# A change to a kernel

A Trainium2 kernel in Tile for eight cores. Each change is traced through the code before it is run; then its result is given, and at the end why.

## The inputs

From the reference program:

~~~python
kernel_name = 'mk_xattn_ffn_d1_seqx_r4_5dd2bf'
~~~

The reference program's inputs, by name, type and shape, before any split over the cores:

~~~text
x: bfloat16 [4, 1024, 256]
ctx_1024: bfloat16 [4, 154, 256]
L0_xattn_Wq: bfloat16 [256, 256]
L0_xattn_bq: bfloat16 [256]
L0_xattn_Wk: bfloat16 [256, 256]
L0_xattn_bk: bfloat16 [256]
L0_xattn_Wv: bfloat16 [256, 256]
L0_xattn_bv: bfloat16 [256]
L0_xattn_Wo: bfloat16 [256, 256]
L0_xattn_bo: bfloat16 [256]
L0_ffn_router_w: bfloat16 [256, 8]
L0_ffn_router_b: bfloat16 [8]
L0_ffn_expert_up: bfloat16 [8, 1024, 256]
L0_ffn_expert_down: bfloat16 [8, 256, 1024]
~~~

## The kernel

This version passes the check below.

~~~python
from concourse import bass, mybir
from concourse.replica_groups import CoreAddress, get_dma_mask_from_physical, logical_to_physical_core_id
BF = mybir.dt.bfloat16
F32 = mybir.dt.float32
F16 = mybir.dt.float16
I32 = mybir.dt.int32
U32 = mybir.dt.uint32
ACTF = mybir.ActivationFunctionType
ALU = mybir.AluOpType
AX = mybir.AxisListType
ENG = mybir.EngineType
GROUP = [list(range(8))]
T, D, H, S, E = 512, 256, 16, 154, 8
HT = 256
NS = 512
EPS = 1e-5
CORES = ("core_a", "core_b", "hbm")
def input_shard_spec():
    return {
        "x": (("core_a", "core_b"), "hbm", None),
        "ctx_1024": (("core_a", "core_b"), None, None),
        "L0_ffn_expert_up": (None, CORES, None),
        "L0_ffn_expert_down": (None, None, CORES),
    }
def kernel(tc, ins, outs):
    nc = tc.nc
    out = outs[0]
    V, A, P, G = nc.vector, nc.scalar, nc.tensor, nc.gpsimd
    with tc.sbuf_pool(name="sb", bufs=1) as sb, tc.psum_pool(name="ps", bufs=1) as ps:
        def b1(shape, dt, name):
            return ps.tile(shape, dt, tag="b1", bufs=4, name=name)
        def b2(shape, dt, name):
            return ps.tile(shape, dt, tag="b2", bufs=2, name=name)
        wall = sb.tile([128, 4, 8, 2, 512], BF, name="wall")
        obig = sb.tile([128, 8, 4, D], BF, name="obig")
        with tc.collective(replica_groups=GROUP, shared_outs=[wall[:], obig[:]], sems=7) as cc:
            with tc.manual_schedule(engines={ENG.PE, ENG.Activation, ENG.DVE, ENG.Pool, ENG.SP}):
                body(tc, nc, ins, out, V, A, P, G, sb, b1, b2, wall, obig, cc)
def body(tc, nc, ins, out, V, A, P, G, sb, b1, b2, wall, obig, cc):
    x = sb.tile([128, 4, D], BF, name="x")
    w4 = sb.tile([128, 4, 2, D], BF, name="w4")
    ctx = sb.tile([77, 2, D], BF, name="ctx")
    up = sb.tile([128, 8, D], BF, name="up")
    dn = sb.tile([128, 8, 2, 128], BF, name="dn")
    rows = sb.tile([128, 4, D], BF, name="rows")
    rw = sb.tile([128, 2, E], BF, name="rw")
    rb = sb.tile([128, E], BF, name="rb")
    ident = sb.tile([128, 128], BF, name="ident")
    ones = sb.tile([128, 128], BF, name="ones")
    avg = sb.tile([128, 128], BF, name="avg")
    m8 = sb.tile([128, 8], BF, name="m8")
    m2 = sb.tile([128, 4], BF, name="m2")
    tri = sb.tile([128, 128], BF, name="tri")
    warm = sb.tile([128, 512], BF, name="warm")
    iota = sb.tile([128, NS], F16, name="iota")
    e8 = sb.tile([128, E], F32, name="e8")
    cmin = sb.tile([1, 2, E], F32, name="cmin")
    epst = sb.tile([128, 1], F32, name="epst")
    nhalf = sb.tile([128, 2], F32, name="nhalf")
    econst = sb.tile([128, 1], F32, name="econst")
    cT = sb.tile([128, 2, S], BF, name="cT")
    ct4 = sb.tile([128, 2, 4, 32], BF, name="ct4")
    kT = sb.tile([128, 2, 160], BF, name="kT")
    va = sb.tile([128, H, 17], BF, name="va")
    vt = sb.tile([128, 4, 4, 17], BF, name="vt")
    yes = [sb.tile([128, 2, HT], BF, name="ye%d" % i) for i in range(2)]
    xgs = [sb.tile([128, 2, 768], BF, name="xg%d" % h) for h in range(2)]
    xv = ins["x"][0].rearrange("(n p) d -> p n d", p=128)
    upv = ins["L0_ffn_expert_up"].rearrange("e p d -> p e d")
    dnv = ins["L0_ffn_expert_down"].rearrange("e (p t) f -> p e t f", t=2)
    def load_w(eng, i, nm):
        eng.dma_start(out=w4[:, i], in_=ins["L0_xattn_" + nm].rearrange("(t p) d -> p t d", p=128))
    V.memset(rb[:], 0.0)
    nc.sync.dma_start(out=x[:, 0:2], in_=xv[:, 0:2])
    nc.scalar.dma_start(out=ctx[:], in_=ins["ctx_1024"][0].rearrange("(p t) d -> p t d", t=2))
    load_w(nc.scalar, 0, "Wk")
    load_w(nc.sync, 2, "Wq")
    nc.sync.dma_start(out=up[:, 0:4], in_=upv[:, 0:4])
    nc.sync.dma_start(out=dn[:, 0:4], in_=dnv[:, 0:4])
    load_w(nc.sync, 1, "Wv")
    nc.sync.dma_start(out=x[:, 2:4], in_=xv[:, 2:4])
    nc.sync.dma_start(out=up[:, 4:8], in_=upv[:, 4:8])
    nc.sync.dma_start(out=dn[:, 4:8], in_=dnv[:, 4:8])
    load_w(nc.sync, 3, "Wo")
    nc.sync.dma_start(out=rw[:], in_=ins["L0_ffn_router_w"].rearrange("(t p) e -> p t e", p=128))
    nc.sync.dma_start(out=rb[0:1], in_=ins["L0_ffn_router_b"].rearrange("(o d) -> o d", o=1))
    A.preload_act_table_set("natural_log_exp_and_others")
    V.memset(rows[:], 0.0)
    V.memset(ones[:], 1.0)
    V.memset(avg[:], 1.0 / 128)
    V.memset(warm[:], 0.0)
    V.memset(ident[:], 1.0)
    V.memset(m8[:], 1.0)
    V.memset(m2[:], 1.0)
    V.memset(tri[:], 1.0)
    V.memset(epst[:], EPS)
    V.memset(nhalf[:], -0.5)
    V.memset(econst[:], 2.718281828459045)
    V.memset(cmin[:, 0], 1.0)
    V.memset(cmin[:, 1], 0.0)
    V.memset(kT[:], 0.0)
    V.memset(ct4[:], 0.0)
    V.memset(va[:, :, 16:17], 1.0)
    for i, nm in ((1, "bk"), (0, "bq"), (2, "bv"), (3, "bo")):
        G.dma_start(out=rows[0:1, i], in_=ins["L0_xattn_" + nm].rearrange("(o d) -> o d", o=1))
        if i == 0:
            G.affine_select(out=ident[:], in_=ident[:], compare_op=ALU.is_equal, fill=0.0, base=0,
                            pattern=[[-1, 128]], channel_multiplier=1)
    G.affine_select(out=m8[:], in_=m8[:], compare_op=ALU.is_ge, fill=0.0, base=0,
                    pattern=[[-16, 8]], channel_multiplier=1)
    G.affine_select(out=m8[:], in_=m8[:], compare_op=ALU.is_ge, fill=0.0, base=15,
                    pattern=[[16, 8]], channel_multiplier=-1)
    G.affine_select(out=m2[:], in_=m2[:], compare_op=ALU.is_ge, fill=0.0, base=0,
                    pattern=[[-32, 4]], channel_multiplier=1)
    G.affine_select(out=m2[:], in_=m2[:], compare_op=ALU.is_ge, fill=0.0, base=25,
                    pattern=[[32, 4]], channel_multiplier=-1)
    G.affine_select(out=tri[:], in_=tri[:], compare_op=ALU.is_gt, fill=0.0, base=0,
                    pattern=[[1, 128]], channel_multiplier=-1)
    G.iota(iota[:], pattern=[[1, NS]], base=0, channel_multiplier=0, allow_small_or_imprecise_dtypes=True)
    G.iota(e8[:], pattern=[[1, E]], base=0, channel_multiplier=0, allow_small_or_imprecise_dtypes=True)
    G.tensor_copy(out=vt[:, :, :, 16], in_=m2[:, None, :].to_broadcast([128, 4, 4]))
    def pads():
        for tl in xgs:
            G.memset(tl[:, :, NS:768], 0.0)
        for tl in yes:
            G.memset(tl[:], 0.0)
    wT = sb.tile([128, 4, 2, D], BF, name="wT")
    bcol = sb.tile([128, 4], F32, name="bcol")
    bob = sb.tile([128, 2, 128], BF, name="bob")
    km = sb.tile([128, 2, 8, 128], BF, name="km")
    kt = sb.tile([128, 2, 8, 32], BF, name="kt")
    xT = sb.tile([128, 4, 2, 128], BF, name="xT")
    qT = sb.tile([128, 2, T], BF, name="qT")
    x1 = sb.tile([128, 4, D], F32, name="x1")
    xb = sb.tile([128, 4, D], BF, name="xb")
    lg = sb.tile([128, 4, E], F32, name="lg")
    ob = sb.tile([128, 4, D], BF, name="ob")
    wmine = sb.tile([128, 4, 2, 512], BF, name="wmine")
    hs = [{"ks": (2 * h, 2 * h + 1), "h": h} for h in range(2)]
    def tl(h, shape, dt, nm):
        t_ = sb.tile(shape, dt, name="%s%d" % (nm, h))
        hs[h][nm] = t_
        return t_
    def weight_T(i, copy, ps=b1):
        pt = ps([128, 2, D], BF, "pt")
        for di in range(2):
            for do in range(2):
                P.transpose(pt[:, di, do * 128:(do + 1) * 128], w4[:, i, do, di * 128:(di + 1) * 128], ident[:])
        copy(out=wT[:, i], in_=pt[:])
    def bias_cols(i, dst, copy=V.tensor_copy, wide=None):
        pb = b1([128, 2], F32, "pb")
        for t in range(2):
            P.matmul(pb[:, t:t + 1], lhsT=rows[:, i, t * 128:(t + 1) * 128], rhs=ones[:, 0:1], start=True, stop=True)
        copy(out=dst, in_=pb[:, :, None].to_broadcast([128, 2, wide]) if wide else pb[:])
    def ln_stats(h, src, nm):
        st, mv = tl(h, [128, 2, 6], F32, nm + "st"), tl(h, [128, 2, 2], F32, nm)
        for i, k in enumerate(hs[h]["ks"]):
            V.bn_stats(out=st[:, i], in_=src[:, k])
        for i in range(2):
            V.bn_aggr(out=mv[:, i], in_=st[:, i])
    def rstd1(h):
        rs = tl(h, [128, 2], F32, "rs1")
        if h == 0:
            A.activation(out=rs[:], in_=hs[h]["l1"][:, :, 1], func=ACTF.Ln, bias=epst[:])
            A.activation(out=rs[:], in_=rs[:], func=ACTF.Exp, scale=-0.5)
        else:
            G.tensor_scalar(out=rs[:], in0=hs[h]["l1"][:, :, 1], scalar1=EPS, scalar2=None, op0=ALU.add)
            G.tensor_tensor(out=rs[:], in0=rs[:], in1=nhalf[:], op=ALU.pow)
    def normal(h, eng, src, dst, mv, rs):
        for i, k in enumerate(hs[h]["ks"]):
            eng.tensor_scalar(out=dst[:, k], in0=src[:, k], scalar1=mv[:, i, 0:1], scalar2=rs[:, i:i + 1],
                              op0=ALU.subtract, op1=ALU.mult)
    xn = sb.tile([128, 4, D], BF, name="xn")
    def xn_T(h, copy):
        xnT = tl(h, [128, 2, HT], BF, "xnT")
        pt = b1([128, 2, HT], BF, "pt")
        for i, k in enumerate(hs[h]["ks"]):
            for d in range(2):
                P.transpose(pt[:, d, i * 128:(i + 1) * 128], xn[:, k, d * 128:(d + 1) * 128], ident[:])
        copy(out=xnT[:], in_=pt[:])
    def q_mm(h):
        pq = hs[h]["pq"] = b1([128, 2, HT], F32, "pq")
        for t in range(2):
            for d in range(2):
                P.matmul(pq[:, t], lhsT=wT[:, 2, d, t * 128:(t + 1) * 128], rhs=hs[h]["xnT"][:, d],
                         start=d == 0, stop=d == 1)
    def q_out(h, t, act):
        qs = slice(h * HT, (h + 1) * HT)
        pq = hs[h]["pq"][:, t]
        if act:
            A.activation(out=qT[:, t, qs], in_=pq, func=ACTF.Identity, bias=bcol[:, t:t + 1])
        else:
            V.tensor_scalar(out=qT[:, t, qs], in0=pq, scalar1=bcol[:, t:t + 1], scalar2=None, op0=ALU.add)
    def mask_keys(eng, t, g):
        hsl = slice(4 * g, 4 * g + 4)
        eng.tensor_tensor(out=km[:, t, hsl], in0=kT[:, t, None, 0:128].to_broadcast([128, 4, 128]),
                          in1=m8[:, hsl, None].to_broadcast([128, 4, 128]), op=ALU.mult)
    def mask_tail(eng, t):
        eng.tensor_tensor(out=kt[:, t], in0=kT[:, t, None, 128:160].to_broadcast([128, 8, 32]),
                          in1=m8[:, :, None].to_broadcast([128, 8, 32]), op=ALU.mult)
    def chunk_T(c, copy, ps=b1):
        pt = ps([128, 2, 512], BF, "pt")
        for j in range(2):
            e = 2 * c + j
            for b in range(2):
                P.transpose(pt[:, j, b * 128:(b + 1) * 128], up[:, e, b * 128:(b + 1) * 128], ident[:])
                P.transpose(pt[:, j, 256 + b * 128:384 + b * 128], dn[:, e, b], ident[:])
        hs[0]["chunk"] = pt
        if copy:
            chunk_out(c, copy)
    def chunk_out(c, copy):
        copy(out=wmine[:, c], in_=hs[0]["chunk"][:])
    def chunk_send(c):
        inc = cc.remote_dma_broadcast_einops(
            wall[:, c].rearrange("p r e f -> p r (e f)"), wmine[:, c].rearrange("p e f -> p (e f)"),
            remote_sem=cc.sems[c], repeat="R p f -> S p R f")
        cc.wait_inc(cc.sems[c], inc, acquire=[wall[:, c]])
    def raw_T(h, copy):
        pt = b1([128, 2, 2, 128], BF, "pt")
        for i in range(2):
            for d in range(2):
                P.transpose(pt[:, i, d], x[:, 2 * h + i, d * 128:(d + 1) * 128], ident[:])
        copy(out=xT[:, 2 * h:2 * h + 2], in_=pt[:])
    def values():
        pv = b1([128, 2, D], F32, "pv")
        for i in range(2):
            for d in range(2):
                P.matmul(pv[:, i], lhsT=cT[:, d, 0:128] if i == 0 else ct4[:, d].rearrange("p a b -> p (a b)"),
                         rhs=wT[:, 1, d], start=d == 0, stop=False)
            P.matmul(pv[:, i], lhsT=ones[:], rhs=rows[:, 2], start=False, stop=True)
        V.tensor_copy(out=va[:, :, 0:16], in_=pv[:, 0].rearrange("p (h d) -> p h d", h=H))
        V.tensor_tensor(out=vt[:, :, :, 0:16], in0=pv[:, 1].rearrange("p (g h d) -> p g h d", g=4, h=4),
                        in1=m2[:, None, :, None].to_broadcast([128, 4, 4, 16]), op=ALU.mult)
    def score_pre(h):
        hs[h]["psc"] = b2([128, 4, HT], F32, "psc")
        return hs[h]["psc"][:, 0:2].rearrange("p a b -> p (a b)")
    def score(h, u, now=True):
        psc = hs[h].pop("psc", None) or b2([128, 4, HT], F32, "psc")
        for j in range(4):
            if u < 4:
                t = u // 2
                lhsT = km[:, t, (4 * u + j) % 8]
            else:
                t = j // 2
                lhsT = kt[:, t, 4 * (j % 2):4 * (j % 2) + 4].rearrange("p a b -> p (a b)")
            P.matmul(psc[:, j], lhsT=lhsT, rhs=qT[:, t, h * HT:(h + 1) * HT], start=True, stop=True)
        hs[h]["psc", u] = psc
        if now:
            score_exp(h, u)
    def score_exp(h, u):
        psc = hs[h]["psc", u]
        pe = sb.tile([128, 4, HT], BF, tag="pe", bufs=5, name="pe")
        A.activation(out=pe[:], in_=psc[:], func=ACTF.Exp, scale=0.25)
        hs[h]["pe", u] = pe
    def attend(h, u, pavs=None, lhs=None, tiles=(0, 1)):
        if "pav" not in hs[h]:
            hs[h]["pav"] = [b1([128, H, 17], F32, "pav%d" % k) for k in range(2)]
        for k in range(2):
            for j in range(4):
                if u < 4:
                    o, rhs = hs[h]["pav"][k][:, 4 * u + j, :], va[:, 4 * u + j, :]
                else:
                    o, rhs = hs[h]["pav"][k][:, 4 * j:4 * j + 4, :], vt[:, j]
                P.matmul(o, lhsT=hs[h]["pe", u][:, j, k * 128:(k + 1) * 128], rhs=rhs, start=u == 0 and j == 0,
                         stop=(u == 4 and j == 3), skip_group_check=True)
    def norm_sums(h, k):
        if k == 0:
            tl(h, [128, 2, H], F32, "rl")
        V.reciprocal(out=hs[h]["rl"][:, k], in_=hs[h]["pav"][k][:, :, 16])
    def sum_check(h):
        rc, ok = tl(h, [128, 2, H], F32, "rc"), tl(h, [128, 2, H], BF, "ok")
        V.tensor_scalar(out=rc[:], in0=hs[h]["rl"][:], scalar1=1e-20, scalar2=1e20, op0=ALU.max, op1=ALU.min)
        V.tensor_tensor(out=ok[:], in0=rc[:], in1=hs[h]["rl"][:], op=ALU.is_equal)
    def sum_flag(h):
        pf = b1([128, 2 * H], F32, "pf")
        P.matmul(pf[:], lhsT=ones[:], rhs=hs[h]["ok"][:].rearrange("p k h -> p (k h)"), start=True, stop=True)
        fl = tl(h, [1, 1], I32, "fl")
        with nc.allow_low_precision(reason="a count of at most 4096 is exact"):
            V.tensor_reduce(out=fl[:], in_=pf[0:1], axis=AX.X, op=ALU.add)
    def unless_safe(h, gelu):
        good = nc.values_load(hs[h]["fl"][:], engines=[ENG.PE, ENG.Activation, ENG.DVE], min_val=0,
                              max_val=256 * H, skip_runtime_bounds_check_because="a count of at most 4096 rows")
        with tc.If(good < 256 * H, preferred_fallthrough_block=False):
            if gelu:
                A.preload_act_table_set("natural_log_exp_and_others")
            for i in range(2):
                attend_max(h, i)
                post_pre(h, i)
                post_mm(h, i)
            for i in range(2):
                post_stats(h, i)
            post_aggr(h)
            A.activation(out=hs[h]["rs2"][:], in_=hs[h]["l2"][:, :, 1], func=ACTF.Ln, bias=epst[:])
            A.activation(out=hs[h]["rs2"][:], in_=hs[h]["rs2"][:], func=ACTF.Exp, scale=-0.5)
            post_copy(h, V.tensor_copy)
            if gelu:
                A.preload_act_table_set("gelu_and_others")
    def attend_max(h, i):
        tok = slice((2 * h + i) * 128, (2 * h + i + 1) * 128)
        for c in range(2):
            for g in range(2):
                pm = b1([128, 4, 128], F32, "pm")
                P.matmul(pm[:], lhsT=qT[:, c, tok], rhs=km[:, c, 4 * g:4 * g + 4], start=True, stop=True)
                A.copy(out=sm[:, 4 * g:4 * g + 4, 0:128], in_=pm[:])
            pm = b1([128, 8, 32], F32, "pm")
            P.matmul(pm[:], lhsT=qT[:, c, tok], rhs=kt[:, c], start=True, stop=True)
            A.copy(out=sm[:, :, 128:S], in_=pm[:, :, 0:26])
            V.tensor_reduce(out=mx[:], in_=sm[:], axis=AX.X, op=ALU.max)
            V.tensor_tensor(out=sm[:], in0=sm[:], in1=mx[:, :, None].to_broadcast([128, 8, S]), op=ALU.subtract)
            V.memset(et[:], 0.0)
            A.activation(out=em[:], in_=sm[:, :, 0:128], func=ACTF.Exp, scale=0.25)
            A.activation(out=et[:, :, 0:26], in_=sm[:, :, 128:S], func=ACTF.Exp, scale=0.25)
            pT = b1([128, 8, 128], BF, "pm")
            for j in range(8):
                P.transpose(pT[:, j], em[:, j], ident[:])
            V.tensor_copy(out=eT[:, 0:8], in_=pT[:])
            pT = b1([128, 2, 128], BF, "pm")
            for j in range(2):
                P.transpose(pT[:, j], et[:, 4 * j:4 * j + 4].rearrange("p a b -> p (a b)"), ident[:])
            V.tensor_copy(out=eT[:, 8:10], in_=pT[:])
            pa = b1([128, 8, 17], F32, "pm")
            for j in range(8):
                P.matmul(pa[:, j], lhsT=eT[:, j], rhs=va[:, 8 * c + j], start=j == 0, stop=False, skip_group_check=True)
            for j in range(2):
                P.matmul(pa[:, 4 * j:4 * j + 4], lhsT=eT[:, 8 + j], rhs=vt[:, 2 * c + j], start=False, stop=j == 1,
                         skip_group_check=True)
            V.reciprocal(out=mx[:], in_=pa[:, :, 16])
            V.tensor_tensor(out=hs[h]["ao"][:, i, 8 * c:8 * c + 8], in0=pa[:, :, 0:16],
                            in1=mx[:, :, None].to_broadcast([128, 8, 16]), op=ALU.mult)
        av = hs[h]["ao"][:, i].rearrange("p h d -> p (h d)")
        pT = b1([128, 2, 128], BF, "pm")
        for d in range(2):
            P.transpose(pT[:, d], av[:, d * 128:(d + 1) * 128], ident[:])
        V.tensor_copy(out=hs[h]["aT"][:, i], in_=pT[:])
    sm = sb.tile([128, 8, S], F32, name="sm")
    mx = sb.tile([128, 8], F32, name="mx")
    em = sb.tile([128, 8, 128], BF, name="em")
    et = sb.tile([128, 8, 32], BF, name="et")
    eT = sb.tile([128, 10, 128], BF, name="eT")
    def attn_out(h, k):
        if k == 0:
            tl(h, [128, 2, H, 16], BF, "ao")
        V.tensor_tensor(out=hs[h]["ao"][:, k], in0=hs[h]["pav"][k][:, :, 0:16],
                        in1=hs[h]["rl"][:, k, :, None].to_broadcast([128, H, 16]), op=ALU.mult)
    def attn_T(h, i, copy, ps=b1):
        pt = ps([128, 2, 128], BF, "pt")
        if i == 0:
            tl(h, [128, 2, 2, 128], BF, "aT")
        av = hs[h]["ao"][:, i].rearrange("p h d -> p (h d)")
        for d in range(2):
            P.transpose(pt[:, d], av[:, d * 128:(d + 1) * 128], ident[:])
        copy(out=hs[h]["aT"][:, i], in_=pt[:])
    rw2 = sb.tile([128, 2, 2, E], BF, name="rw2")
    mw2 = sb.tile([128, 3, 2, E], BF, name="mw2")
    rbb = sb.tile([128, E], F32, name="rbb")
    def split(dst, src, shape, nm):
        hi32 = sb.tile(shape, F32, name=nm)
        G.tensor_copy(out=dst[0], in_=src)
        G.tensor_copy(out=hi32[:], in_=dst[0])
        G.tensor_tensor(out=dst[1], in0=src, in1=hi32[:], op=ALU.subtract)
    def router_weights1():
        pr = b1([128, 2, E], F32, "pr")
        for d in range(2):
            P.matmul(pr[:, 0], lhsT=ones[:], rhs=rw[:, d], start=d == 0, stop=d == 1)
        P.matmul(pr[:, 1], lhsT=ones[:], rhs=rb[:], start=True, stop=True)
        rwc = sb.tile([128, 2, E], F32, name="rwc")
        for d in range(2):
            V.scalar_tensor_tensor(out=rwc[:, d], in0=pr[:, 0], scalar=-1.0 / D, in1=rw[:, d],
                                   op0=ALU.mult, op1=ALU.add)
        V.tensor_copy(out=rbb[:], in_=pr[:, 1])
        split((rw2[:, :, 0], rw2[:, :, 1]), rwc[:], [128, 2, E], "rwh")
    def router_weights2():
        pr = b1([128, 3, E], F32, "pr")
        for i in range(2):
            for o in range(2):
                for w in range(2):
                    P.matmul(pr[:, i], lhsT=w4[:, 3, o, i * 128:(i + 1) * 128], rhs=rw2[:, o, w],
                             start=o + w == 0, stop=o + w == 2)
        for o in range(2):
            for w in range(2):
                P.matmul(pr[:, 2], lhsT=bob[:, o], rhs=rw2[:, o, w], start=o + w == 0, stop=o + w == 2)
        mw = sb.tile([128, 3, E], F32, name="mw")
        A.copy(out=mw[:], in_=pr[:])
        split((mw2[:, :, 0], mw2[:, :, 1]), mw[:], [128, 3, E], "mwh")
    def post_pre(h, i):
        if ("po", i) not in hs[h]:
            hs[h]["po", i] = b1([128, D], F32, "po")
        po = hs[h]["po", i]
        P.matmul(po[:], lhsT=ones[:], rhs=rows[:, 3], start=True, stop=False)
        P.matmul(po[:], lhsT=ident[:], rhs=x[:, 2 * h + i], start=False, stop=False)
    def post_mm(h, i):
        po = hs[h]["po", i]
        for d in range(2):
            P.matmul(po[:], lhsT=hs[h]["aT"][:, i, d], rhs=wT[:, 3, d], start=False, stop=d == 1)
    def post_stats(h, i):
        if "l2" not in hs[h]:
            tl(h, [128, 2, 6], F32, "l2st")
            tl(h, [128, 2, 2], F32, "l2")
        V.bn_stats(out=hs[h]["l2st"][:, i], in_=hs[h]["po", i][:])
    def post_aggr(h):
        for i in range(2):
            V.bn_aggr(out=hs[h]["l2"][:, i], in_=hs[h]["l2st"][:, i])
    def post_copy(h, copy):
        for i in range(2):
            copy(out=x1[:, 2 * h + i], in_=hs[h]["po", i][:])
    def post_logits(h):
        if "pl" not in hs[h]:
            hs[h]["pl"] = b1([128, 2, E], F32, "pl")
        pl = hs[h]["pl"]
        for i, k in enumerate(hs[h]["ks"]):
            ops = [(avg[:], mw2[:, 2, w]) for w in range(2)]
            ops += [(xT[:, k, d], rw2[:, d, w]) for d in range(2) for w in range(2)]
            ops += [(hs[h]["aT"][:, i, d], mw2[:, d, w]) for d in range(2) for w in range(2)]
            for n, (l, r) in enumerate(ops):
                P.matmul(pl[:, i], lhsT=l, rhs=r, start=n == 0, stop=n == len(ops) - 1)
    def rstd2(h):
        mv, ve, rs = hs[h]["l2"], tl(h, [128, 2], F32, "ve"), tl(h, [128, 2], F32, "rs2")
        V.tensor_scalar(out=ve[:], in0=mv[:, :, 1], scalar1=EPS, scalar2=None, op0=ALU.add)
        G.tensor_tensor(out=rs[:], in0=ve[:], in1=nhalf[:], op=ALU.pow)
    def normal2(h):
        if h == 0:
            normal(h, G, x1, xb, hs[h]["l2"], hs[h]["rs2"])
            return
        mv, rs, nb = hs[h]["l2"], hs[h]["rs2"], tl(h, [128, 2], F32, "nb")
        V.scalar_tensor_tensor(out=nb[:], in0=mv[:, :, 0], scalar=-1.0, in1=rs[:], op0=ALU.mult, op1=ALU.mult)
        for i, k in enumerate(hs[h]["ks"]):
            A.activation(out=xb[:, k], in_=x1[:, k], func=ACTF.Identity, bias=nb[:, i:i + 1], scale=rs[:, i:i + 1])
    def route(h):
        for i, k in enumerate(hs[h]["ks"]):
            V.scalar_tensor_tensor(out=lg[:, k], in0=hs[h]["pl"][:, i], scalar=hs[h]["rs2"][:, i:i + 1], in1=rbb[:],
                                   op0=ALU.mult, op1=ALU.add)
        srt, idx = tl(h, [128, 2, 8], F32, "srt"), tl(h, [128, 2, 8], U32, "idx")
        for i, k in enumerate(hs[h]["ks"]):
            V.max(out=srt[:, i], in_=lg[:, k])
        for i, k in enumerate(hs[h]["ks"]):
            V.max_index(out=idx[:, i], in_max=srt[:, i], in_values=lg[:, k])
        idf = tl(h, [128, 2, 2], F32, "idf")
        V.tensor_copy(out=idf[:], in_=idx[:, :, 0:2])
        cm = tl(h, [128, 2, 2, 2, E], F32, "cm")
        for w, op in enumerate((ALU.is_equal, ALU.is_gt)):
            V.tensor_tensor(out=cm[:, w], in0=e8[:, None, None, :].to_broadcast([128, 2, 2, E]),
                            in1=idf[:, :, :, None].to_broadcast([128, 2, 2, E]), op=op)
        mk = tl(h, [128, 2, 2, E], BF, "mk")
        V.tensor_tensor(out=mk[:].rearrange("p k w e -> p w k e"), in0=cm[:, :, :, 0], in1=cm[:, :, :, 1], op=ALU.add)
    def route_mm(h):
        mk = hs[h]["mk"]
        pp = hs[h]["pp"] = b1([128, 4, E], F32, "pp")
        P.matmul(pp[:, 2:4], lhsT=ones[:], rhs=mk[:, 0], start=True, stop=False)
        P.matmul(pp[:, 2:4], lhsT=ones[:], rhs=mk[:, 1], start=False, stop=True)
        for k in range(2):
            P.matmul(pp[:, k], lhsT=tri[:], rhs=mk[:, k, 0], start=True, stop=False)
            if k:
                P.matmul(pp[:, k], lhsT=ones[:], rhs=mk[:, 0, 0], start=False, stop=False)
            for k2 in range(2):
                P.matmul(pp[:, k], lhsT=ones[:], rhs=mk[:, k2, 1], start=False, stop=k2 == 1)
    def slots(h):
        pp, cm = hs[h]["pp"], hs[h]["cm"]
        cnt = tl(h, [1, 2, E], I32, "cnt")
        V.tensor_tensor(out=cnt[:], in0=pp[0:1, 2:4], in1=cmin[:], op=ALU.max)
        sp, sl = tl(h, [128, 2, 2, E], F32, "sp"), tl(h, [128, 2, 2], F32, "sl")
        V.tensor_tensor(out=sp[:], in0=cm[:, 0], in1=pp[:, 0:2, None, :].to_broadcast([128, 2, 2, E]), op=ALU.mult)
        V.tensor_reduce(out=sl[:], in_=sp[:], axis=AX.X, op=ALU.add)
    def one_hots(h, b):
        oh = tl(h, [128, 2, 2, 256], BF, "oh%d" % b)
        for k in range(2):
            for j in range(2):
                V.tensor_scalar(out=oh[:, k, j], in0=iota[:, b * 256:(b + 1) * 256],
                                scalar1=hs[h]["sl"][:, k, j:j + 1], scalar2=None, op0=ALU.is_equal)
    def fill(tile_, n):
        for _ in range(n):
            P.matmul(tile_, lhsT=warm[:, 0:128], rhs=warm[:], start=True, stop=True)
    def gather_pre(h, b, nfill=0):
        pg = hs[h]["pg", b] = b1([128, 2, 256], F32, "pg")
        fill(pg[:].rearrange("p a b -> p (a b)"), nfill)
    def gather(h, b, copy):
        pg = hs[h]["pg", b]
        for d in range(2):
            for i, k in enumerate(hs[h]["ks"]):
                for j in range(2):
                    P.matmul(pg[:, d], lhsT=xb[:, k, d * 128:(d + 1) * 128],
                             rhs=hs[h]["oh%d" % b][:, i, j], start=i + j == 0, stop=i + j == 2)
        bs = slice(b * 256, (b + 1) * 256)
        copy(out=xgs[h][:, :, bs], in_=pg[:])
    def choice_exp(h):
        ex, srt = tl(h, [128, 2, 8], F32, "ex"), hs[h]["srt"]
        G.tensor_tensor(out=ex[:], in0=srt[:], in1=srt[:, :, 0:1].to_broadcast([128, 2, 8]), op=ALU.subtract)
        if h == 0:
            A.activation(out=ex[:], in_=ex[:], func=ACTF.Exp)
            return
        G.tensor_tensor(out=ex[:], in0=econst[:, None, :].to_broadcast([128, 2, 8]), in1=ex[:], op=ALU.pow)
    def choice_weights(h):
        ex, w1, dg = hs[h]["ex"], tl(h, [128, 2], F32, "w1"), tl(h, [128, 2, 128], BF, "dg")
        V.tensor_reduce(out=w1[:], in_=ex[:], axis=AX.X, op=ALU.add)
        V.reciprocal(out=w1[:], in_=w1[:])
        for k in range(2):
            V.tensor_scalar(out=dg[:, k], in0=ident[:], scalar1=ex[:, k, 1:2], scalar2=None, op0=ALU.mult)
        tl(h, [128, 4, HT], BF, "ow")
    def slot_weights(h, b, copy):
        pw = b1([128, 2, HT], F32, "pw")
        for b2_ in range(2):
            bs = slice(b2_ * 128, (b2_ + 1) * 128)
            for k in range(2):
                o = pw[:, b2_, k * 128:(k + 1) * 128]
                P.matmul(o, lhsT=hs[h]["oh%d" % b][:, k, 0, bs], rhs=ident[:], start=True, stop=False)
                P.matmul(o, lhsT=hs[h]["oh%d" % b][:, k, 1, bs], rhs=hs[h]["dg"][:, k], start=False, stop=True)
        copy(out=hs[h]["ow"][:, 2 * b:2 * b + 2], in_=pw[:])
    why = "counts and offsets of at most 512 one-hot slots"
    def load4(h, w, engine, q):
        _, v = nc.values_load_multi_w_load_instructions(
            hs[h]["cnt"][:, w, 4 * q:4 * q + 4], engines=[engine], min_val=1 - w, max_val=HT * (1 + w),
            skip_runtime_bounds_check_because=why)
        return list(v)
    def shapes(h, eng, kind, key, pattern):
        regs = [eng.shape_register(8 * h + e) for e in range(E)]
        for q in range(2):
            n = load4(h, 0, kind, q)
            eng.move_shape(regs[4 * q:4 * q + 4], [[(1, i)] + pattern for i in n])
        hs[h][key] = regs
    def sizes_pe(h):
        shapes(h, P, ENG.PE, "rp", [])
    def sizes_act(h):
        shapes(h, A, ENG.Activation, "ra", [(HT, 4)])
    def sizes_dve(h):
        shapes(h, V, ENG.DVE, "rv", [(HT, 2)])
        hs[h]["offv"] = load4(h, 1, ENG.DVE, 0) + load4(h, 1, ENG.DVE, 1)
        tl(h, [128, 2, 768], BF, "yT")
    def sizes_pool(h):
        hs[h]["offg"] = load4(h, 1, ENG.Pool, 0) + load4(h, 1, ENG.Pool, 1)
    def fetch(h, e):
        if e == 0:
            hs[h]["xe", 0] = xgs[h][:, :, 0:HT]
            return
        xe = sb.tile([128, 2, HT], BF, tag="xe", bufs=4, name="xe")
        G.tensor_copy(out=xe[:], in_=xgs[h][:, :, bass.ds(hs[h]["offg"][e], HT)])
        hs[h]["xe", e] = xe
    def up_(h, e):
        hh = sb.tile([128, 8, HT], BF, tag="hh", bufs=2, name="hh")
        hs[h]["hh", e] = hh
        rp, ra, xe = hs[h]["rp"][e], hs[h]["ra"][e], hs[h]["xe", e]
        for g in range(2):
            ph = b2([128, 4, HT], F32, "ph")
            for r in range(4):
                for d in range(2):
                    P.matmul(ph[:, r].shape_from_register(rp),
                             lhsT=wall[:, e // 2, 4 * g + r, e % 2, d * 128:(d + 1) * 128],
                             rhs=xe[:, d].shape_from_register(rp), start=d == 0, stop=d == 1)
            A.activation(out=hh[:, 4 * g:4 * g + 4].shape_from_register(ra), in_=ph[:].shape_from_register(ra),
                         func=ACTF.Gelu)
    def down_(h, e):
        rp, rv, hh = hs[h]["rp"][e], hs[h]["rv"][e], hs[h]["hh", e]
        py = b1([128, 2, HT], F32, "py")
        for t in range(2):
            for r in range(8):
                P.matmul(py[:, t].shape_from_register(rp),
                         lhsT=wall[:, e // 2, r, e % 2, 256 + t * 128:384 + t * 128],
                         rhs=hh[:, r].shape_from_register(rp), start=r == 0, stop=r == 7)
        ye = yes[e % 2]
        V.tensor_copy(out=ye[:].shape_from_register(rv), in_=py[:].shape_from_register(rv))
        V.tensor_copy(out=hs[h]["yT"][:, :, bass.ds(hs[h]["offv"][e], HT)], in_=ye[:])
    def combine_T(h):
        ys = tl(h, [128, 4, D], BF, "ys")
        yv = ys[:].rearrange("p b (q t) -> p b t q", t=2)
        for g in range(2):
            pt = b1([128, 2, 2, 128], BF, "pt")
            for b in range(2):
                for d in range(2):
                    P.transpose(pt[:, b, d], hs[h]["yT"][:, d, (2 * g + b) * 128:(2 * g + b + 1) * 128], ident[:])
            (V.tensor_copy, A.copy)[g](out=yv[:, 2 * g:2 * g + 2], in_=pt[:])
    def combine_mm(h):
        ys = hs[h]["ys"]
        for i in range(2):
            k = 2 * h + i
            pz = b1([128, D], F32, "pz")
            for b in range(4):
                P.matmul(pz[:], lhsT=hs[h]["ow"][:, b, i * 128:(i + 1) * 128], rhs=ys[:, b], start=b == 0, stop=b == 3)
            V.scalar_tensor_tensor(out=ob[:, k], in0=pz[:], scalar=hs[h]["w1"][:, i:i + 1], in1=x1[:, k],
                                   op0=ALU.mult, op1=ALU.add)
    ov = out.rearrange("b (g k p) d -> p (b g) k d", g=2, p=128)
    def send(ks, sem):
        inc = cc.remote_dma_broadcast_einops(
            obig[:, :, ks].rearrange("p r k d -> p r (k d)"), ob[:, ks].rearrange("p k d -> p (k d)"),
            remote_sem=sem, repeat="R p f -> S p R f")
        cc.wait_inc(sem, inc, acquire=[obig[:, :, ks]])
        for k in range(ks.start, ks.stop):
            nc.sync.dma_start(out=ov[:, :, k], in_=obig[:, :, k])
    def send_root(pieces):
        def phys(arm, r):
            return logical_to_physical_core_id(arm.logical - arm.logical % 8 + r, arm.node_id_4)
        for arm in tc.SwitchCoreId([ENG.Pool, ENG.SP], n=256):
            rank, root = arm.logical % 8, phys(arm, 0)
            if rank:
                to = CoreAddress.from_physical(root)
                for k, sem in pieces:
                    cc.remote_dma(obig[:, rank, k], ob[:, k], remote_sem=sem, pid=to.pnc, routing_id=to.rid,
                                  dma_engine_mask=get_dma_mask_from_physical(phys(arm, rank), root))
            else:
                inc = sum(get_dma_mask_from_physical(phys(arm, r), root).bit_count() for r in range(1, 8))
                for k, sem in pieces:
                    cc.wait_inc(sem, inc, acquire=[obig[:, 1:8, k]])
                    nc.sync.dma_start(out=ov[:, 0, k], in_=ob[:, k])
                    nc.sync.dma_start(out=ov[:, 1:8, k], in_=obig[:, 1:8, k])
    wu = b1([128, 512], F32, "wu")
    fill(wu[:], 5)
    ln_stats(0, x, "l1")
    rstd1(0)
    pt = b1([128, 2, 2, 80], BF, "pt")
    for d in range(2):
        for t in range(2):
            P.transpose(pt[:, d, t, 0:77], ctx[:, t, d * 128:(d + 1) * 128], ident[0:77, 0:77])
    V.tensor_copy(out=cT[:].rearrange("p d (t k) -> p d t k", t=2), in_=pt[:, :, :, 0:77])
    G.tensor_copy(out=ct4[:, :, :, 0:26], in_=cT[:, :, None, 128:154].to_broadcast([128, 2, 4, 26]))
    raw_T(0, A.copy)
    weight_T(0, A.copy)
    normal(0, V, x, xn, hs[0]["l1"], hs[0]["rs1"])
    weight_T(2, V.tensor_copy)
    xn_T(0, V.tensor_copy)
    bias_cols(1, bcol[:, 2:4])
    pks = []
    for t in range(2):
        pk = b1([128, S], F32, "pk")
        pks.append(pk)
        for d in range(2):
            P.matmul(pk[:], lhsT=wT[:, 0, d, t * 128:(t + 1) * 128], rhs=cT[:, d], start=d == 0, stop=d == 1)
    V.tensor_scalar(out=kT[:, 0, 0:S], in0=pks[0][:], scalar1=bcol[:, 2:3], scalar2=None, op0=ALU.add)
    A.activation(out=kT[:, 1, 0:S], in_=pks[1][:], func=ACTF.Identity, bias=bcol[:, 3:4])
    bias_cols(0, bcol[:, 0:2])
    q_mm(0)
    mask_keys(V, 0, 0)
    q_out(0, 0, True)
    mask_keys(G, 1, 0)
    mask_keys(V, 0, 1)
    sc = score_pre(0)
    fill(sc, 2)
    score(0, 0)
    q_out(0, 1, False)
    weight_T(1, V.tensor_copy)
    score(0, 1)
    chunk_T(0, V.tensor_copy)
    mask_keys(G, 1, 1)
    mask_tail(G, 1)
    mask_tail(G, 0)
    chunk_send(0)
    ln_stats(1, x, "l1")
    score(0, 2)
    values()
    rstd1(1)
    score(0, 3)
    score(0, 4)
    router_weights1()
    bias_cols(3, bob[:], A.copy, 128)
    chunk_T(1, V.tensor_copy)
    chunk_send(1)
    pads()
    normal(1, V, x, xn, hs[1]["l1"], hs[1]["rs1"])
    attend(0, 0)
    attend(0, 1)
    attend(0, 2)
    attend(0, 3)
    weight_T(3, A.copy, b2)
    attend(0, 4)
    xn_T(1, A.copy)
    for k in range(2):
        norm_sums(0, k)
        attn_out(0, k)
    attn_T(0, 0, V.tensor_copy, b2)
    post_pre(0, 0)
    q_mm(1)
    attn_T(0, 1, V.tensor_copy, b2)
    q_out(1, 0, True)
    q_out(1, 1, True)
    sum_check(0)
    router_weights2()
    post_mm(0, 0)
    post_stats(0, 0)
    post_pre(0, 1)
    post_mm(0, 1)
    sum_flag(0)
    post_stats(0, 1)
    post_copy(0, A.copy)
    score(1, 0, False)
    post_aggr(0)
    rstd2(0)
    unless_safe(0, False)
    post_logits(0)
    score_exp(1, 0)
    normal2(0)
    score(1, 1)
    attend(1, 0)
    score(1, 2)
    chunk_T(2, None)
    route(0)
    chunk_out(2, V.tensor_copy)
    chunk_send(2)
    attend(1, 1)
    score(1, 3)
    route_mm(0)
    slots(0)
    one_hots(0, 0)
    attend(1, 2)
    choice_exp(0)
    score(1, 4)
    A.preload_act_table_set("gelu_and_others")
    attend(1, 3)
    sizes_act(0)
    sizes_pool(0)
    one_hots(0, 1)
    gather_pre(0, 0)
    gather(0, 0, V.tensor_copy)
    sizes_pe(0)
    gather_pre(0, 1)
    gather(0, 1, A.copy)
    attend(1, 4)
    for e in range(5):
        fetch(0, e)
    sizes_dve(0)
    for k in range(2):
        norm_sums(1, k)
        attn_out(1, k)
    sum_check(1)
    order = [(0, e) for e in range(8)] + [(1, e) for e in range(8)]
    def after(n):
        if n == 0:
            chunk_T(3, V.tensor_copy)
            chunk_send(3)
            raw_T(1, A.copy)
        if n == 1:
            sum_flag(1)
            attn_T(1, 0, V.tensor_copy)
            attn_T(1, 1, V.tensor_copy)
            for i in range(2):
                post_pre(1, i)
            fetch(0, 5)
        if n == 2:
            for i in range(2):
                post_mm(1, i)
                post_stats(1, i)
            post_aggr(1)
            rstd2(1)
            post_copy(1, V.tensor_copy)
            fetch(0, 6)
        if n == 3:
            unless_safe(1, True)
            post_logits(1)
            fetch(0, 7)
            route(1)
        if n == 4:
            normal2(1)
            route_mm(1)
            slots(1)
            one_hots(1, 0)
            one_hots(1, 1)
            choice_exp(1)
        if n == 6:
            gather_pre(1, 0)
            gather(1, 0, A.copy)
            gather_pre(1, 1)
            gather(1, 1, V.tensor_copy)
        if n == 7:
            sizes_pe(1)
            sizes_act(1)
            sizes_pool(1)
            sizes_dve(1)
            for e in range(4):
                fetch(1, e)
            choice_weights(0)
        if n == 8:
            slot_weights(0, 0, V.tensor_copy)
            slot_weights(0, 1, A.copy)
            fetch(1, 4)
        if n == 9:
            combine_T(0)
            fetch(1, 5)
        if n == 10:
            combine_mm(0)
            send(slice(0, 2), cc.sems[4])
            fetch(1, 6)
            choice_weights(1)
        if n == 11:
            slot_weights(1, 0, V.tensor_copy)
            fetch(1, 7)
        if n == 12:
            slot_weights(1, 1, V.tensor_copy)
    for n in range(len(order) + 1):
        if n < len(order):
            up_(*order[n])
        if n:
            down_(*order[n - 1])
        after(n)
    combine_T(1)
    combine_mm(1)
    send_root(((2, cc.sems[5]), (3, cc.sems[6])))
~~~

## The check

Each version is built for the chip and then run in the instruction-level simulator with its race detector on. The run must end, and the outputs must be finite and agree with the reference within bounds. A version can fail by a data race, a semaphore race, a deadlock, NaN or inf, wrong values, a read of memory that it has not written, or a refusal by the build. The simulator fills memory that was never written with NaN and refuses most reads of bytes that still belong to an earlier tile. Tile gives a tile its slot at its first write; tiles of one tag take their slots in the order in which the code first writes them, while other ready work may be reordered; a deadlock over slots is found when the kernel is built.

## Change 1, to the kernel above

~~~diff
--- before.py
+++ after.py
@@ -56,6 +56,7 @@
     e8 = sb.tile([128, E], F32, name="e8")
     cmin = sb.tile([1, 2, E], F32, name="cmin")
     epst = sb.tile([128, 1], F32, name="epst")
+    shift = sb.tile([128, 1], F32, name="shift")
     nhalf = sb.tile([128, 2], F32, name="nhalf")
     econst = sb.tile([128, 1], F32, name="econst")
     cT = sb.tile([128, 2, S], BF, name="cT")
@@ -94,6 +95,7 @@
     V.memset(m2[:], 1.0)
     V.memset(tri[:], 1.0)
     V.memset(epst[:], EPS)
+    V.memset(shift[:], -30.0)
     V.memset(nhalf[:], -0.5)
     V.memset(econst[:], 2.718281828459045)
     V.memset(cmin[:, 0], 1.0)
@@ -250,7 +252,7 @@
     def score_exp(h, u):
         psc = hs[h]["psc", u]
         pe = sb.tile([128, 4, HT], BF, tag="pe", bufs=5, name="pe")
-        A.activation(out=pe[:], in_=psc[:], func=ACTF.Exp, scale=0.25)
+        A.activation(out=pe[:], in_=psc[:], func=ACTF.Exp, bias=shift[:], scale=0.25)
         hs[h]["pe", u] = pe
     def attend(h, u, pavs=None, lhs=None, tiles=(0, 1)):
         if "pav" not in hs[h]:
@@ -269,7 +271,7 @@
         V.reciprocal(out=hs[h]["rl"][:, k], in_=hs[h]["pav"][k][:, :, 16])
     def sum_check(h):
         rc, ok = tl(h, [128, 2, H], F32, "rc"), tl(h, [128, 2, H], BF, "ok")
-        V.tensor_scalar(out=rc[:], in0=hs[h]["rl"][:], scalar1=1e-20, scalar2=1e20, op0=ALU.max, op1=ALU.min)
+        V.tensor_scalar(out=rc[:], in0=hs[h]["rl"][:], scalar1=1e-20, scalar2=1e30, op0=ALU.max, op1=ALU.min)
         V.tensor_tensor(out=ok[:], in0=rc[:], in1=hs[h]["rl"][:], op=ALU.is_equal)
     def sum_flag(h):
         pf = b1([128, 2 * H], F32, "pf")
@@ -546,17 +548,22 @@
                              rhs=xe[:, d].shape_from_register(rp), start=d == 0, stop=d == 1)
             A.activation(out=hh[:, 4 * g:4 * g + 4].shape_from_register(ra), in_=ph[:].shape_from_register(ra),
                          func=ACTF.Gelu)
-    def down_(h, e):
-        rp, rv, hh = hs[h]["rp"][e], hs[h]["rv"][e], hs[h]["hh", e]
-        py = b1([128, 2, HT], F32, "py")
+    def down_mm(h, e, last=False):
+        rp, hh = hs[h]["rp"][e], hs[h]["hh", e]
+        py = hs[h]["py", e] = b1([128, 2, HT], F32, "py")
         for t in range(2):
+            if last:
+                P.matmul(py[:, t], lhsT=warm[:, 0:128], rhs=warm[:, 0:HT], start=True, stop=False, skip_group_check=True)
             for r in range(8):
                 P.matmul(py[:, t].shape_from_register(rp),
                          lhsT=wall[:, e // 2, r, e % 2, 256 + t * 128:384 + t * 128],
-                         rhs=hh[:, r].shape_from_register(rp), start=r == 0, stop=r == 7)
-        ye = yes[e % 2]
-        V.tensor_copy(out=ye[:].shape_from_register(rv), in_=py[:].shape_from_register(rv))
-        V.tensor_copy(out=hs[h]["yT"][:, :, bass.ds(hs[h]["offv"][e], HT)], in_=ye[:])
+                         rhs=hh[:, r].shape_from_register(rp), start=r == 0 and not last, stop=r == 7,
+                         skip_group_check=last)
+    def down_out(h, e, last=False):
+        rv, ye, py = hs[h]["rv"][e], yes[e % 2], hs[h]["py", e]
+        if not last:
+            V.tensor_copy(out=ye[:].shape_from_register(rv), in_=py[:].shape_from_register(rv))
+        V.tensor_copy(out=hs[h]["yT"][:, :, bass.ds(hs[h]["offv"][e], HT)], in_=py[:] if last else ye[:])
     def combine_T(h):
         ys = tl(h, [128, 4, D], BF, "ys")
         yv = ys[:].rearrange("p b (q t) -> p b t q", t=2)
@@ -596,8 +603,9 @@
             else:
                 inc = sum(get_dma_mask_from_physical(phys(arm, r), root).bit_count() for r in range(1, 8))
                 for k, sem in pieces:
+                    nc.sync.dma_start(out=ov[:, 0, k], in_=ob[:, k])
+                for k, sem in pieces:
                     cc.wait_inc(sem, inc, acquire=[obig[:, 1:8, k]])
-                    nc.sync.dma_start(out=ov[:, 0, k], in_=ob[:, k])
                     nc.sync.dma_start(out=ov[:, 1:8, k], in_=obig[:, 1:8, k])
     wu = b1([128, 512], F32, "wu")
     fill(wu[:], 5)
@@ -712,15 +720,15 @@
     attend(1, 4)
     for e in range(5):
         fetch(0, e)
-    sizes_dve(0)
     for k in range(2):
         norm_sums(1, k)
         attn_out(1, k)
     sum_check(1)
+    sizes_dve(0)
     order = [(0, e) for e in range(8)] + [(1, e) for e in range(8)]
     def after(n):
         if n == 0:
-            chunk_T(3, V.tensor_copy)
+            chunk_T(3, A.copy)
             chunk_send(3)
             raw_T(1, A.copy)
         if n == 1:
@@ -736,10 +744,9 @@
                 post_stats(1, i)
             post_aggr(1)
             rstd2(1)
-            post_copy(1, V.tensor_copy)
+            post_copy(1, A.copy)
             fetch(0, 6)
         if n == 3:
-            unless_safe(1, True)
             post_logits(1)
             fetch(0, 7)
             route(1)
@@ -749,24 +756,25 @@
             slots(1)
             one_hots(1, 0)
             one_hots(1, 1)
-            choice_exp(1)
+        if n == 5:
+            sizes_act(1)
+            sizes_dve(1)
+            choice_weights(0)
         if n == 6:
+            sizes_pe(1)
+            sizes_pool(1)
             gather_pre(1, 0)
             gather(1, 0, A.copy)
             gather_pre(1, 1)
             gather(1, 1, V.tensor_copy)
         if n == 7:
-            sizes_pe(1)
-            sizes_act(1)
-            sizes_pool(1)
-            sizes_dve(1)
             for e in range(4):
                 fetch(1, e)
-            choice_weights(0)
         if n == 8:
             slot_weights(0, 0, V.tensor_copy)
             slot_weights(0, 1, A.copy)
             fetch(1, 4)
+            choice_exp(1)
         if n == 9:
             combine_T(0)
             fetch(1, 5)
@@ -784,8 +792,13 @@
         if n < len(order):
             up_(*order[n])
         if n:
-            down_(*order[n - 1])
+            down_mm(*order[n - 1], n == len(order))
+        if n == 3:
+            unless_safe(1, True)
+        if n:
+            down_out(*order[n - 1], n == len(order))
         after(n)
+    fill(b1([128, 512], F32, "wu")[:], 3)
     combine_T(1)
     combine_mm(1)
     send_root(((2, cc.sems[5]), (3, cc.sems[6])))
~~~

### Trace

1. The diff in order.
- `shift`: a new [128,1] F32 tile, memset to -30.0 on DVE.
- `score_exp`: `bias=shift[:]` added to the Exp into `pe`.
- `sum_check`: upper clamp 1e20 becomes 1e30.
- `down_` splits into `down_mm` (PE, tag `b1` tile `py`) and `down_out` (DVE). The last expert gets a zero matmul first and skips `ye`.
- `send_root`: both root copies of `ob` go ahead of both waits.
- `sizes_dve(0)` moves after `sum_check(1)`.
- `chunk_T(3)` and `post_copy(1)` move from DVE to ACT.
- `unless_safe(1, True)` moves between `down_mm` and `down_out` at n == 3.
- `sizes_act/dve(1)` and `choice_weights(0)` go to n == 5, `sizes_pe/pool(1)` to n == 6, `choice_exp(1)` to n == 8.
- A three-matmul `fill` into a new `b1` tile comes before `combine_T(1)`.

2. `shift` is written by `V.memset(shift[:], -30.0)` in the prologue, ahead of any score. The ScalarE page of the Trainium skill gives `func(scale * in + bias)`, with bias allowed as a [128,1] operand, so ACT computes exp(0.25s - 30). The factor e^-30, about 9.4e-14, is common to numerator and sum.

3. Do the numbers survive? For scores near zero, 154 keys give a sum near 1.4e-11 and a reciprocal near 7e10. BF16 has an eight-bit exponent, so 1e-13 is normal there. `attn_out` multiplies `pav` by `rl`, cancelling the factor. Padded tail keys get e^-30, but `vt` values for them are masked through `m2`, including column 16, as before.

4. Does the guard still fit? `rl` below 1e30 means a sum above 1e-30; 1e-20 still bounds a sum at 1e20. With 1e20 kept, the ordinary 7e10 would fit too; 1e30 leaves more room for low scores. Outside it, `ok` is 0 and `attend_max` recomputes with its own maximum and no shift. Finite ordinary rows give 256·16 = 4096 and skip the block.

5. `down_mm`, ordinary trip: e = 0 writes `py[:, t]` with the same flags as before, and `down_out` reads the same `py` from `hs[h]["py", e]`. At n = 1 and n = 8 they sit back to back, h and e both from `order[n - 1]`. Names `rp`, `hh`, `rv` are each fetched in the half that uses them.

6. Last trip, n = 16, h = 1, e = 7. `py` is 2·256·4 = 2048 B, one bank. For t = 0 the zero matmul with `start=True` clears the bank's bits, writes zeros to 256 columns and sets their bits; the eight register-shaped matmuls then add to their first n columns. For t = 1 another `start=True` clears the bits of the whole bank.

7. Does that second clear damage t = 0? The PSUM page says `first_mm` clears bits and not data, and t = 0 has no further matmul. Its sums stay, and all 512 columns have been written before DVE reads `py[:]`. `warm` is zero since the prologue, so the product is 0. The ordinary path relies on the same clear between its two halves.

8. The last copy writes `yT[:, :, off:off+256]` from F32 PSUM to BF16 SBUF, one PSUM input, legal on DVE. The offset is at most 512, so the end is at most 768, the tile's width. Columns past the count become zero instead of old `ye` content. Counts of two choices per 256 tokens total 512, so columns 0..511 are all covered.

9. `unless_safe(1)` now runs while `py` of (0,2) is open. Tag `b1` has four slots. Count at n = 3: `po` 0 and `po` 1 are live, because the block rewrites them; `py` (0,2) is live; `py` (0,1) was read at n = 2. The `pf` and two `pt` tiles of n = 1 are finished. One slot is free.

10. Is one slot enough inside the block, or does PE wait for ever? Each `pm` is written by PE, copied by `A.copy`, and only then is the next `pm` written. Each `pT` is drained by `V.tensor_copy`; `pa` is drained by reciprocal and multiply before the next `pT` or `pm`. `post_pre` finds `("po", i)` present and takes no slot. Never are two new `b1` tiles needed together, so the chain advances with one. No instruction in the block waits for `down_out`; after the block DVE reads `py`.

11. After the block `post_logits(1)` takes `pl`. Free by then are the block's slot and the two `po` slots. `route_mm` `pp` at n = 4 comes alongside `py`, still within four. `gather_pre` at n = 6 needs two `pg`, each drained.

12. `post_copy(1, A.copy)` reads the `po` banks after `post_stats` on DVE; Tile orders accesses to one bank by two engines. `x1` is next written in the If by DVE and read by `normal2(1)`, both tracked. `A.copy` under the Gelu table is harmless: copy is in every set. The same goes for `chunk_T(3, A.copy)`: `wmine[:, 3]` is complete before `chunk_send(3)` reads it, and that send needs no arrival on semaphore 3, so no cross-core cycle appears. First use of chunk 3 is e = 6.

13. Size loads: `slots(1)` writes `cnt` at n = 4; the loads at n = 5 and 6 follow. Shape registers for h = 1 are 8..15, separate from 0..7 still in use by experts 5..7. DVE then has offsets 5, 6, 7 of h = 0 and eight new ones, eleven held values; before, it held one plus eight at that point. The register limit is not in the Trainium skill; a few more live values are no evident overflow. Pool's first-half offsets end with `fetch(0, 7)` at n = 3. `yT` for h = 1 is created in `sizes_dve(1)`, first used at n = 9.

14. `choice_exp(1)` at n = 8 precedes `choice_weights(1)` at n = 10; its `srt` comes from `route(1)` at n = 3. `choice_weights(0)` at n = 5 reads `ex` from before the loop and creates `ow` before n = 8. `sizes_dve(0)` still precedes the first `down_mm`/`down_out` at n = 1.

15. `send_root`: the removed line travels to a loop of its own. `ob[:, 2]` and `ob[:, 3]` are both written by `combine_mm(1)` and read under Tile's tracking; the wait never protected `ob`, only `obig[:, 1:8, k]`, whose read still follows its own wait. Semaphore totals are unchanged.

16. The final `fill` writes a full-bank `b1` tile that nobody reads, exactly as the opening `wu` does. Every earlier `b1` tile has its readers issued, the last `py` in `down_out`, so a slot frees.

17. No fault was found. The riskiest new place is the If block with `py` held, leaving one `b1` slot; it closes on `A.copy(out=sm[...], in_=pm[:])` and the other drains that free each tile before the next. The accumulate-on-zero bank is second, closed by `start=True` on the zero matmul. The version is expected to pass.

Verdict before the run: it passes the check (chance of passing: 82 in 100).

### Result

The version deadlocked.

~~~text
concourse.bass_interp.DeadlockException: Deadlock detected!
Tile pm_1232 (needed by I-1230, BassTileConditionalBlock from kernel.py::285) is waiting for a slot of tag 'b1' of pool 'ps' (bufs=4); only 3 of that tag's slots are held (by po_1121, po_1124, py_1208), but this control-flow block can't start until as many are free as its body uses.
If the tiles on a line above must be live at the same time, raise bufs= for their tag or give some of them another tag.
Core 0, ins I-1421, InstTensorCopy from kernel.py::565 deadlocked waiting for instruction I-1230, BassTileConditionalBlock from kernel.py::285 to start in instruction I-1421
Core 0, ins I-1422, InstTensorCopy from kernel.py::566 deadlocked waiting for instruction I-1421, InstTensorCopy from kernel.py::565 to complete in instruction I-1422
Core 0, ins I-1424, InstMatmult from kernel.py::417 deadlocked waiting for instruction I-1230, BassTileConditionalBlock from kernel.py::285 to start in instruction I-1424
Core 0, ins I-1424, InstMatmult from kernel.py::417 deadlocked waiting for instruction I-1405, InstMatmult from kernel.py::335 to start in instruction I-1424
Core 0, ins I-1425, InstMatmult from kernel.py::417 deadlocked waiting for instruction I-1424, InstMatmult from kernel.py::417 to start in instruction I-1425
Core 0, ins I-1425, InstMatmult from kernel.py::417 deadlocked waiting for instruction I-1405, InstMatmult from kernel.py::335 to start in instruction I-1425
Core 0, ins I-1426, InstMatmult from kernel.py::417 deadlocked waiting for instruction I-1425, InstMatmult from kernel.py::417 to start in instruction I-1426
Core 0, ins I-1427, InstMatmult from kernel.py::417 deadlocked waiting for instruction I-1
~~~

## Trying a fix

The message says that the conditional block I-1230 cannot start until tag b1 has as many free slots as its body uses. po_1121, po_1124 and py_1208 hold three of four. The two po tiles must stay, since the block rewrites them. py_1208 is likely the tile that down_mm(0, 2) wrote just before unless_safe(1, True); it is freed only by down_out, placed behind the block, where the DVE copy I-1421 waits for I-1230. So the block waits for a slot whose release waits for the block. Step 10 counted slots tile by tile, but a block claims its whole need at entry. The tail is cut. A repair can release py before entry. Putting down_out ahead of unless_safe does that and restores the two free slots of the passing kernel; unless_safe(0, False) already enters without a py.

~~~diff
--- before.py
+++ after.py
@@ -794,8 +794,8 @@
         if n:
             down_mm(*order[n - 1], n == len(order))
+        if n:
+            down_out(*order[n - 1], n == len(order))
         if n == 3:
             unless_safe(1, True)
-        if n:
-            down_out(*order[n - 1], n == len(order))
         after(n)
     fill(b1([128, 512], F32, "wu")[:], 3)
~~~

At n == 3 the DVE copy out of py now precedes the block, so only the two po tiles hold b1 slots at entry, as in the passing kernel. The patch adds no tile. Faults hidden so far remain possible: DVE now carries eleven offsets after n == 5 where nine were held before, and the last expert adds register-shaped matmuls onto a zeroed bank. Neither shows a definite fault, so passing is likely. Chance of passing: 85 in 100.

The patched version passed the check.

The run confirms that the build gets past the block with `down_out` ahead of `unless_safe(1, True)`, and that the rest of the change passes; the patched version was not run on a chip. The patch cures the fault for the check. It gives up keeping `py` open across the block, with its DVE copies behind the branch. Placing `unless_safe(1, True)` ahead of `down_mm` would also leave that slot free at entry.

## Why change 1 failed

The rule comes from the message: a control-flow block "can't start until as many are free as its body uses". With one of the four `b1` slots free, the block was refused, so its body needs more than one. Before the change, `down_` wrote and drained `py` ahead of the block; only the two `po` tiles were then held, and two free slots suffice, as the passing runs show.

On a chip. The build stops while the instructions are being ordered, so no program exists and nothing reaches a chip.

The trace in hindsight. Step 9 had correctly counted "One slot is free", with both `po` tiles and `py` held. Step 10 then ran the body instruction by instruction and concluded "the chain advances with one". It assumed without checking that a block may enter with one slot and recycle it through its own drains.

The step even wrote "after the block DVE reads `py`", which is half of the cycle. "No instruction in the block waits for `down_out`" asked the wrong question: the start of the block does.

The printed loop showed that free slots at block entry fell from two to one, while the body still names several `b1` tiles (`pm`, `pT`, `pa`). Step 17 ranked this place as the riskiest, yet closed it on drains inside the body, which come too late to let the block start.

To carry over. When a change moves a conditional block between a tile's writer and the reader that frees it, compare the tag's free slots at block entry with what the body needs reserved. Drains inside the body cannot supply a slot needed for the block to start.
